# A change to a kernel

A Trainium2 kernel in raw Bass. Each change is traced through the code before it is run; then its result is given, and at the end why.

## The inputs

The reference program's inputs, by name, type and shape:

~~~text
x: float32 [12500, 48]
src: int32 [200000]
dst: int32 [200000]
edge_attr_16: float32 [200000, 16]
edge_weight: float32 [200000]
L1_gnn_W1: float32 [112, 128]
L1_gnn_b1: float32 [128]
L1_gnn_W2: float32 [128, 128]
L1_gnn_b2: float32 [128]
L1_gnn_W3: float32 [128, 48]
L1_gnn_b3: float32 [48]
L2_gnn_W: float32 [48, 48]
L2_gnn_b: float32 [48]
L3_gnn_W: float32 [48, 48]
L3_gnn_b: float32 [48]
L3_gnn_gamma: float32 [48]
L3_gnn_beta: float32 [48]
~~~

## The kernel

This version passes the check below. Parts that the changes do not touch are left out, as marked.

~~~python
from contextlib import ExitStack
import concourse.bass as bass
from concourse import mybir
P = 128
TILES = 8
SLOTS = 4
GROUP = P * TILES
WIN = 2 * P
F32 = mybir.dt.float32
BF16 = mybir.dt.bfloat16
FP8 = mybir.dt.float8e4
I32 = mybir.dt.int32
# ... lines 13 to 20 left out
CAP = 32
QB4 = P // CAP
NSRC = (18, 16, 16, 16, 16, 16)
NTILE = (18, 16, 16, 16, 16, 17)
OVR = 1
def build(nc, x, src, dst, edge_attr, edge_weight, W1, b1, W2, b2, W3, b3, L2_W, L2_b,
          L3_W, L3_b, gamma, beta, out):
    N, D = x.shape
# ... lines 29 to 41 left out
    HALF = TILES // 2
    HC = H + 1
    assert EREST % TILES == 0 and sum(NSRC) == NB and NB % 7 == 0
    NGRP = -(-NB // QB4)
    NSB = NB + 1
    SLOTW = NGRP * NSB
    NBATCH = len(NSRC)
    FIRST_TILE = [sum(NTILE[:b]) for b in range(NBATCH)]
    G_COLS = [n * P // 4 for n in NSRC]
# ... lines 51 to 55 left out
    with ctx:
        def sb(name, shape, dt=F32):
            return ctx.enter_context(nc.sbuf_tensor(name, shape, dt))
# ... lines 59 to 65 left out
        def stage():
            held, names = ExitStack(), {}
            def local(name):
                if name not in names:
                    names[name] = held.enter_context(nc.semaphore(name))
                return names[name]
# ... lines 72 to 126 left out
        banks = pb("banks", [P, 8, 512])
# ... lines 128 to 134 left out
        def clear(sems, gathers=()):
            for s in gathers:
                nc.gpsimd.dma_reset(range(s.num, s.num + 1))
            if gathers:
                nc.all_engine_barrier()
            for s in [*sems, *gathers]:
                nc.sync.sem_clear(s)
            nc.all_engine_barrier()
# ... lines 143 to 147 left out
        def load_nodes(eng, to, frm, done):
            n = 0
            eng.dma_start(to[:, 0:NFULL, :], frm[0:NFULL * P, :].rearrange("(b p) f -> p b f", p=P)).then_inc(done, 16)
            n += 16
            if NREST:
                eng.dma_start(to[0:NREST, NFULL, :], frm[NFULL * P:N, :]).then_inc(done, 16)
# ... lines 154 to 277 left out
        with nc.Block() as block:
            @block.sync
            def _(sp):
# ... lines 281 to 285 left out
                for to, frm in ( (W2_s, W2), (W3_s, W3), (L2_s, L2_W), (L3_s, L3_W)):
                    sp.dma_start(to[:, :], frm).then_inc(par, 16)
                    n += 16
                for to, frm in ((b1_c, b1), (b2_c, b2)):
                    sp.dma_start(to[:, :], frm.rearrange("(p a) -> p a", a=1)).then_inc(par, 16)
                    n += 16
                for to, frm in ((b3_r, b3), (l2b_r, L2_b), (l3b_r, L3_b), (gam_r, gamma), (bet_r, beta)):
                    sp.dma_start(to[:, :], frm.rearrange("(a f) -> a f", a=1).broadcast_to([P, frm.shape[0]])).then_inc(par, 16)
# ... lines 294 to 324 left out
        held, local = stage()
# ... lines 326 to 349 left out
        with nc.Block() as block:
# ... lines 351 to 372 left out
            def _(act):
                with act.Fori(0, NG // 2) as t:
                    for j in range(4):
# ... lines 376 to 379 left out
                        if u == 0:
                            act.wait_ge(ranked, n + START)
                            nc.scalar.copy(carry[0:1, 1, :], totals[0][0:1, :]).then_inc(carried_in, 1)
                        else:
                            blk = act.value_load(base_blk[0:1, bass.ds(g, 1)], min_val=0, max_val=NB - 1)
                            nxt = act.value_load(base_blk[0:1, bass.ds(g + 1, 1)], min_val=0, max_val=NB - 1)
                            nc.scalar.copy(counts[0:1, bass.ds(blk * NB, KEYS)], totals[1][0:1, :]).then_inc(count_kept, 1)
                            act.wait_ge(count_kept, t * 2 + (j // 2 + 1))
                            act.wait_ge(ranked, n + START)
                            nc.scalar.copy(carry[0:1, 0, :], counts[0:1, bass.ds(nxt * NB, KEYS)]).then_inc(carried_in, 1)
            @block.vector
            def _(dve):
# ... lines 392 to 399 left out
                def turn(t, last):
                    for j in range(4):
                        g, u, h = t * 2 + j // 2, j % 2, j // 2
                        n = t * 4 + j
                        dve.wait_ge(read_out, n + 2)
                        if j < 2 or not last:
                            make_hot(t * 2 + (j + 2) // 2, (j + 2) % 4)
                        dve.wait_ge(ranked, n + (START + 1))
                        for k in range(HALF):
                            m = nc.vector.tensor_tensor_reduce(out=picked_rank[:, k, :], in0=ranks[u][:, k // 2, k % 2 * KEYS:(k % 2 + 1) * KEYS],
                                                               in1=by_key[:, j, k, :], scale=1.0, scalar=0.0, op0=ALU.mult, op1=ALU.add,
                                                               accum_out=rank_now[:, h, u * HALF + k:u * HALF + k + 1])
                        m.then_inc(read_out, 1)
                        if u:
                            dve.wait_ge(read_out, n + 3)
                            nc.vector.tensor_copy(rk[:, bass.ds(g, 1), :].rearrange("p a k -> p (a k)"), rank_now[:, h, :]).then_inc(rank_kept, 1)
# ... lines 416 to 426 left out
        with nc.Block() as block:
# ... lines 428 to 487 left out
            def _(pe):
# ... lines 489 to 494 left out
                nc.tensor.matmul(banks[:, 4, 0:2], ones[:, :], chk_rank[:, 0:2], start=True, stop=True).then_inc(k_flag, 1)
# ... lines 496 to 501 left out
        def aggregate_block(weighted):
            TG = SLOTS
            turns = NG // TG
            idx_ready, hot_ready, gathered, summed = (slot_sems(f"agg_{n}") for n in ("idx", "onehot", "gathered", "summed"))
            step, window, taken, added, scaled, high, rest, middle, parts_ready = (
                sem(f"agg_{n}") for n in ("step", "window", "slot_taken", "added", "scaled", "high", "rest", "middle", "parts"))
            nstep = 2 if weighted else 1
            with nc.Block() as block:
# ... lines 510 to 512 left out
                def _(act):
                    def set_indices(t, j):
                        l, u, n = at(t, j)
                        act.wait_ge(summed[u], n + 1)
                        nc.scalar.copy(idx[:, u, :], src_i[:, bass.ds(l, 1), :].rearrange("p a k -> p (a k)")).then_inc(idx_ready[u], 1)
                    for j in range(SLOTS - 1):
                        set_indices(0, j)
                    with act.Fori(0, turns) as t:
                        for j in range(TG):
# ... lines 522 to 525 left out
                            else:
                                act.wait_ge(gathered[u], n * (16 * TILES) + 16 * TILES)
                            nc.scalar.copy(parts48[:, u, :, 0:D], msg[:, u, :, :]).then_inc(high, 1)
                            act.wait_ge(rest, l + 1)
                            nc.scalar.copy(parts48[:, u, :, D:2 * D], msg[:, u, :, :]).then_inc(middle, 1)
                @block.gpsimd
                def _(pool):
# ... lines 533 to 537 left out
                    def gather(u, k):
                        pool.indirect_dma_start(
                            out=msg[:, u, k, :], out_offset=None, in_=table,
                            in_offset=bass.IndirectOffsetOnAxis(ap=idx[:, u, k:k + 1], axis=0),
                        ).then_inc(gathered[u], 16)
                    with pool.Fori(0, turns) as t:
                        for j in range(TG):
                            claim(t, j)
                            for k in range(TILES):
                                gather(j % SLOTS, k)
                @block.vector
                def _(dve):
# ... lines 550 to 555 left out
                    def make_onehots(t, j):
# ... lines 557 to 561 left out
                        if weighted:
# ... lines 563 to 565 left out
                    def add_sums(t, j):
                        l, u, n = at(t, j)
                        blk = dve.value_load(base_blk[0:1, bass.ds(l, 1)], min_val=0, max_val=NB - 1)
                        here = acc[:, bass.ds(blk * D, 2 * D)].rearrange("p (a f) -> p a f", a=2)
                        dve.wait_ge(summed[u], n + 2)
                        for c in range(3):
                            dve.wait_ge(added, l * 3 + (c + START))
                            nc.vector.tensor_tensor(here, here, ps[u % 2][:, :, c * D:(c + 1) * D], ALU.add).then_inc(added, 1)
                    make_onehots(0, 0)
                    with dve.Fori(0, turns) as t:
                        for j in range(TG):
                            l, u, n = at(t, j)
                            make_onehots(t, j + 1)
                            if weighted:
                                dve.wait_ge(gathered[u], n * (16 * TILES) + 16 * TILES)
# ... lines 581 to 585 left out
                            nc.vector.tensor_tensor(msg[:, u, :, :], msg[:, u, :, :], parts48[:, u, :, 0:D], ALU.subtract).then_inc(rest, 1)
# ... lines 587 to 592 left out
                def _(pe):
# ... lines 594 to 596 left out
                    with pe.Fori(0, turns) as t:
# ... lines 598 to 607 left out
            clear([*idx_ready, *hot_ready, *summed, step, window, taken, added, scaled, high, rest, middle, parts_ready], gathered)
        def aggregate_all(weighted):
            with nc.Fori(0, sweeps):
                aggregate_block(weighted)
        def count_sources():
            keys = onehot_b[:, 0, :, 0:2 * P].rearrange("p k (a e) -> p k a e", a=2)
            held, local = stage()
            shown, counted, step = (local(f"count_{n}") for n in ("shown", "counted", "step"))
            with nc.Block() as block:
                @block.vector
                def _(dve):
                    nc.vector.memset(outdeg[:, :], 0.0).then_inc(step, 1)
                    dve.sem_inc(counted, 1)
                    with dve.Fori(0, NG) as g:
# ... lines 622 to 628 left out
                def _(pe):
                    with pe.Fori(0, NG) as g:
# ... lines 631 to 635 left out
            clear([shown, counted, step])
            held.close()
        accD_raw = arena[:, 0:NGRP * QB4 * D]
        accD = accD_raw[:, 0:NB * D].rearrange("p (b f) -> p b f", f=D)
# ... lines 640 to 647 left out
        def end_hop():
            with nc.Block() as block:
# ... lines 650 to 657 left out
                def _(act):
                    nc.scalar.copy(fcur[:, NB // 2:NB, :], accD[:, NB // 2:NB, :]).then_inc(kept_acc, 1)
                    act.wait_ge(kept_acc, 2)
                    nc.scalar.copy(accD[:, NB // 2:NB, :], f01[:, NB // 2:NB, :])
# ... lines 662 to 666 left out
            clear([kept_acc, hop_store])
        def place_slots():
            held, local = stage()
            slots = part(0, NGRP * QB4 * NSB)
# ... lines 671 to 675 left out
            prepared, valued_a, value_picked, free_seen = (local(f"place_{n}") for n in ("prepared", "valued_a", "value_picked", "free_seen"))
            values = [part(23756 + u * TILES * P, TILES * P).rearrange("p (k v n) -> p k v n", k=TILES, v=2) for u in range(2)]
            tile_hot, row_hot, valued, summed, placed = (local(f"place_{n}") for n in ("tile_hot", "row_hot", "valued", "summed", "placed"))
            with nc.Block() as block:
                @block.scalar
                def _(act):
                    with act.Fori(0, NG // 2) as t:
                        for u in range(2):
# ... lines 684 to 686 left out
                            nc.scalar.copy(value_now[:, u, :], slot_val[:, bass.ds(g, 1), HALF:TILES, :].rearrange("p a k v -> p (a k v)")).then_inc(value_picked, 1)
# ... lines 688 to 696 left out
                def _(dve):
# ... lines 698 to 714 left out
                    def add_slots(g, u):
                        blk = dve.value_load(base_blk[0:1, bass.ds(g, 1)], min_val=0, max_val=NB - 1)
                        here = slots[:, bass.ds(blk * NSB, NSB)]
                        dve.wait_ge(summed, g + 3)
                        dve.wait_ge(placed, g + 3)
                        nc.vector.tensor_tensor(here, here, banks[:, u, 0:NSB], ALU.add).then_inc(placed, 1)
# ... lines 721 to 728 left out
                    def turn(g, u, more):
                        if more:
                            make_rows(g + 2, u)
                        add_slots(g, u)
                        if more:
                            make_values(g + 2, u)
                            make_tiles(g + 2, u)
# ... lines 736 to 739 left out
                    with dve.Fori(0, NG // 2 - 1) as t:
                        turn(t * 2, 0, True)
                        turn(t * 2 + 1, 1, True)
                    turn(NG - 2, 0, False)
                    turn(NG - 1, 1, False)
                @block.tensor
                def _(pe):
                    pe.sem_inc(summed, 2)
                    with pe.Fori(0, NG // 2) as t:
                        for u in range(2):
# ... lines 750 to 754 left out
                            for k in range(TILES):
                                m = nc.tensor.matmul(banks[:, u, 0:NSB], values[u][:, k, :, :].rearrange("p v n -> p (v n)"), by_tile[u][:, k, :],
                                                     start=k == 0, stop=k == TILES - 1)
                            m.then_inc(summed, 1)
            clear([prepared, valued_a, value_picked, free_seen, tile_hot, row_hot, valued, summed, placed])
            plane = [part(9900 + i * SLOTW, SLOTW) for i in range(4)]
            slots_v = slots.rearrange("p (d q s) -> p d q s", q=QB4, s=NSB)
# ... lines 762 to 764 left out
            moved, m_zero, d_step = local("slots_moved"), local("slots_zeroed"), local("decode_step")
            with nc.Block() as block:
                def move(eng, v):
                    n = 0
                    for q in range(QB4):
                        rows = slice(q * CAP, (q + 1) * CAP)
                        for h in range(2):
                            frm = slots_v[(v * 2 + h) * CAP:(v * 2 + h + 1) * CAP, :, :, :]
                            to = plane[v * 2 + h].rearrange("p (d s) -> p d s", s=NSB)[rows, :, :]
                            if h == 0:
                                eng.dma_start(to, frm[:, :, q, :]).then_inc(moved, 16)
                            elif q:
                                eng.dma_start(to, frm[:, :, q - 1, :]).then_inc(moved, 16)
                            else:
                                eng.dma_start(to[:, 1:NGRP, :], frm[:, 0:NGRP - 1, QB4 - 1, :]).then_inc(moved, 16)
# ... lines 780 to 788 left out
                def _(dve):
# ... lines 790 to 796 left out
                    dve.wait_ge(moved, 16 * 4 * QB4)
# ... lines 798 to 811 left out
                    link(nc.vector.tensor_copy(part(28900 + P, NGRP), ov[1]))
# ... lines 813 to 818 left out
            clear([moved, m_zero, d_step])
            packed = part(4950, ROW_COLS)
            hot_src = [part(25686 + u * 1152, 1152, BF16) for u in range(2)]
            turned = [banks[:, 3 * u:3 * u + 3, :].rearrange("p a n -> p (a n)").bitcast(BF16) for u in range(2)]
            src_hot, turned_done, g_kept, s_hot = (local(f"pack_{n}") for n in ("src_hot", "turned", "g_kept", "s_hot"))
            sent = [local(f"pack_sent{b}") for b in range(NBATCH)]
            hi_key = part(28900 + P, NGRP)
            hi_hot = part(28900 + 2 * P, NB // 2 + 1, BF16)[:, 0:NB]
            deg_zero = local("degrees_zeroed")
            sent_seen, both_seen = (local(f"pack_{n}") for n in ("sent_seen", "both_seen"))
            ACT_B = NBATCH - 1
# ... lines 830 to 832 left out
            negated, s_far, s_hot_a = (local(f"pack_{n}") for n in ("negated", "s_far", "s_hot_a"))
# ... lines 834 to 843 left out
            with nc.Block() as block:
                @block.vector
                def _(dve):
                    nc.vector.memset(degrees, 0.0).then_inc(deg_zero, 1)
                    with dve.Fori(0, NGRP) as d:
                        for b in range(NBATCH):
                            at = bass.ds(d * NSB + FIRST_TILE[b], NTILE[b])
                            dve.wait_ge(turned_done, d * NBATCH + (b + 1))
# ... lines 852 to 857 left out
                    dve.wait_ge(turned_done, NGRP * NBATCH + 2)
                    nc.vector.tensor_copy(outdeg[:, :], degrees)
                @block.tensor
                def _(pe):
# ... lines 862 to 864 left out
                    with pe.Fori(0, NGRP) as d:
                        for b in range(NBATCH):
                            pe.wait_ge(src_hot, d * NBATCH + (b + 1))
                            pe.wait_ge(g_kept, d * NBATCH + (b + 1))
# ... lines 869 to 878 left out
                def _(act):
                    act.sem_inc(s_hot_a, 1)
                    with act.Fori(0, NGRP) as d:
# ... lines 882 to 886 left out
                        for b in range(NBATCH):
                            for i in range(b * 3, min(b * 3 + 3, NTILE[ACT_B])):
                                m = nc.scalar.activation(far[:, i * P:(i + 1) * P], iota_b[:, 0:P], ACT.Abs, bias=neg_key[:, i:i + 1])
                            m.then_inc(s_far, 1)
                            act.wait_ge(turned_done, d * NBATCH + (b + 3))
                            act.wait_ge(sent[b], d * 16 + 16)
                            act.sem_inc(sent_seen, 1)
                            g_part = packed[:, BATCH_AT[b]:BATCH_AT[b] + G_COLS[b]].bitcast(FP8)
                            for i in range(0, NSRC[b], 8):
                                n = min(8, NSRC[b] - i)
                                m = nc.scalar.copy(g_part[:, i * P:(i + n) * P], turned[b % 2][:, i * P:(i + n) * P], saturate=True)
                            m.then_inc(g_kept, 1)
                        act.wait_ge(s_far, d * NBATCH + NBATCH)
                        act.sem_inc(sent_seen, 1)
                        nc.scalar.activation(s_part(ACT_B), far, ACT.Relu, bias=1.0, scale=-1.0).then_inc(s_hot_a, 1)
                @block.sync
                def _(sp):
                    for b in range(NBATCH):
                        sp.sem_inc(sent[b], 16)
                    with sp.Fori(0, NGRP) as d:
                        for b in range(NBATCH):
                            sp.wait_ge(g_kept, d * NBATCH + (b + 3))
                            sp.sem_inc(both_seen, 1)
                            if b == ACT_B:
                                sp.wait_ge(s_hot_a, d + 2)
                            else:
                                sp.wait_ge(s_hot, d * (NBATCH - 1) + (b + 1))
                            sp.sem_inc(both_seen, 1)
                            sp.dma_start(gs[bass.ds(d * P, P), BATCH_AT[b]:BATCH_AT[b] + BATCH_COLS[b]],
                                         packed[:, BATCH_AT[b]:BATCH_AT[b] + BATCH_COLS[b]]).then_inc(sent[b], 16)
                    for b in range(NBATCH):
# ... lines 918 to 923 stand in the diff
        x_low = part(9600, 2400, BF16)
# ... lines 925 to 930 stand in the diff
        assert MP_AT + 3 * 3 * MT * D <= RING_AT and RING_AT + NBATCH * max(BATCH_COLS) <= A_END
        def spmm(x_raw, frm, again):
            held, local = stage()
# ... lines 934 to 941 stand in the diff
                return slice(c * XBL * D, (c + 1) * XBL * D)
            with nc.Block() as block:
                @block.sync
                def _(sp):
                    def fetch(d, b):
                        sp.dma_start(ring[b], gs[bass.ds(d * P, P), BATCH_AT[b]:BATCH_AT[b] + BATCH_COLS[b]]).then_inc(ring_in[b], 16)
                    for b in range(NBATCH):
                        fetch(0, b)
                    if again:
                        sp.wait_ge(x_taken, XCH)
                        sp.dma_start(table_v, xc_raw[:, 0:NB * D].rearrange("p (b f) -> p b f", f=D)).then_inc(x_stored, 16)
                    with sp.Fori(1, NGRP) as d:
                        for b in range(NBATCH):
                            sp.wait_ge(s_done, d * NBATCH + (b - NBATCH + 1 + 3))
                            sp.sem_inc(slot_seen, 1)
                            fetch(d, b)
                def bank_tiles(b, h):
                    n = NTILE[b] - NSRC[b] if h == H_SPLIT - 1 else 0
                    per = NSRC[b] // 2
                    if H_SPLIT == 2:
                        return slice(h * per, h * per + per + n), banks[:, 2 * (b % 2) + h, 0:(per + n) * D].rearrange("p (t f) -> p t f", f=D)
                    return slice(0, NSRC[b]), banks[:, 2 * (b % 2):2 * (b % 2) + 2, 0:per * D].rearrange("p h (t f) -> p h t f", f=D)
                def as_bank(v):
                    return v if H_SPLIT == 2 else v.rearrange("p (h t) f -> p h t f", h=2)
                @block.scalar
                def _(act):
# ... lines 968 to 974 stand in the diff
                            act.sem_inc(top_seen, 1)
                            for h in range(H_SPLIT):
                                tiles, bank = bank_tiles(b, h)
                                if NTILE[b] > NSRC[b] and h == H_SPLIT - 1:
                                    act.wait_ge(ov_done, d + (1 + OVR))
                                    act.sem_inc(top_seen, 1)
                                act.wait_ge(m_done, n * H_SPLIT + (h + 1))
                                m = nc.scalar.copy(as_bank(mp_b[:, b % 3, 0, tiles, :, 1]), bank)
# ... lines 983 to 995 stand in the diff
                                pool.wait_ge(r_done, n * H_SPLIT + 3 * H_SPLIT)
                                nc.gpsimd.tensor_tensor(mp[:, b % 3, 2, 0:NTILE[b], :], mp[:, b % 3, 1, 0:NTILE[b], :],
                                                        mp_b[:, b % 3, 1, 0:NTILE[b], :, 1], ALU.subtract).then_inc(lo_done, 1)
                                if b == 2:
                                    if again:
                                        pool.wait_ge(x_stored, 16)
                                    pool.wait_ge(ov_done, t * OVR + (i + 1))
                                    nc.gpsimd.tensor_copy(idx_now[:, i:i + 1], idx_ov[:, bass.ds(t * OVR + i, 1)]).then_inc(ov_picked, 1)
                                    pool.wait_ge(ov_picked, t * OVR + (i + 1))
                                    pool.sem_inc(ov_seen, 1)
                                    pool.indirect_dma_start(
# ... lines 1007 to 1026 stand in the diff
                            d = t * OVR + i
                            for b in range(NBATCH):
                                n = d * NBATCH + b
                                r, g, e = b % 3, NSRC[b], NTILE[b]
                                half = g // 2
                                at = d * NSB + FIRST_TILE[b]
                                dve.wait_ge(g_done, n + 1)
                                if e > g:
                                    dve.wait_ge(ov_in[i], t * 16 + 16)
                                    nc.vector.tensor_scalar(banks[:, 2 * (b % 2) + 1, half * D:(half + 1) * D], ov_rows[:, i, :], wslot[:, bass.ds(at + g, 1)], None,
                                                            ALU.mult).then_inc(ov_done, 1)
                                for h in range(H_SPLIT):
                                    if H_SPLIT == 2:
                                        bank = banks[:, 2 * (b % 2) + h, 0:half * D].rearrange("p (t f) -> p t f", f=D)
                                        w = wslot[:, bass.ds(at + h * half, half)].unsqueeze(2).broadcast_to([P, half, D])
                                    else:
                                        bank = banks[:, 2 * (b % 2):2 * (b % 2) + 2, 0:half * D].rearrange("p h (t f) -> p h t f", f=D)
                                        w = wslot[:, bass.ds(at, g)].rearrange("p (h t) -> p h t", h=2).unsqueeze(3).broadcast_to([P, 2, half, D])
                                    nc.vector.tensor_tensor(bank, bank, w, ALU.mult).then_inc(m_done, 1)
                                for h in range(H_SPLIT):
                                    tiles, bank = bank_tiles(b, h)
                                    dve.wait_ge(top_done, n * H_SPLIT + (h + 1))
                                    m = nc.vector.tensor_tensor(as_bank(mp[:, r, 1, tiles, :]), bank, as_bank(mp_b[:, r, 0, tiles, :, 1]), ALU.subtract)
# ... lines 1050 to 1063 stand in the diff
                        pe.wait_ge(ring_in[b], d * 16 + 16)
                        pe.wait_ge(r_done, (d * NBATCH + (b + 1)) * H_SPLIT)
                        pe.sem_inc(g_seen, 1)
                        hot = ring[b][:, 0:G_COLS[b]].bitcast(FP8)
                        half = NSRC[b] // 2
                        for i in range(NSRC[b]):
                            s = FIRST_TILE[b] + i
                            if i == 0 or s % XBL == 0:
                                pe.wait_ge(x_ready, s // XBL + 1)
                            cols = slice(s * D, (s + 1) * D)
                            to = banks[:, 2 * (b % 2) + i // half, i % half * D:(i % half + 1) * D]
                            for c, x_part in enumerate((x_split[:, cols, 1], rest_split[:, cols, 1], x_low[:, cols])):
                                m = nc.tensor.matmul(to, hot[:, i * P:(i + 1) * P], x_part, start=c == 0, stop=c == 2)
                        m.then_inc(g_done, 1)
                    def scatter(d, b):
# ... lines 1079 to 1085 stand in the diff
                                rows = slice(q * CAP, (q + 1) * CAP)
                                m = nc.tensor.matmul(banks[:, 4 + q, 0:3 * D], hot[rows, i * P:(i + 1) * P], mp_b[rows, b % 3, :, i, :, 1],
                                                     start=b == 0 and i == 0, stop=b == NBATCH - 1 and i == NTILE[b] - 1)
                        m.then_inc(s_done, 1)
                    pe.sem_inc(s_done, 3)
                    gather(0, 0)
                    gather(0, 1)
                    with pe.Fori(0, NGRP - 1) as d:
                        for b in range(NBATCH):
                            gather(d + (b + 2) // NBATCH, (b + 2) % NBATCH)
                            scatter(d, b)
                    for b in range(NBATCH):
# ... lines 1098 to 1104 stand in the diff
                spmm(x_raw, accD_raw, False)
            with nc.Else():
                aggregate_all(False)
        start_hop()
        with nc.If(fast_ok == 1):
            place_slots()
            with nc.Block() as block:
                @block.vector
                def _(dve):
                    nc.vector.tensor_copy(accD, fcur)
                    nc.vector.memset(accD_raw[:, NB * D:NGRP * QB4 * D], 0.0)
            with nc.Fori(0, HOPS):
                spmm(xc_raw, f01_raw, True)
            with nc.Block() as block:
                @block.vector
                def _(dve):
                    nc.vector.tensor_copy(fcur, accD)
        with nc.Else():
            with nc.Fori(0, HOPS):
                aggregate_all(True)
                end_hop()
            count_sources()
        x_again, x_in_again = sem("x_again"), sem("x_in_again")
        with nc.Block() as block:
            @block.vector
            def _(dve):
                nc.vector.memset(f01[:, NB - 1, :], 0.0).then_inc(x_again, 1)
                nc.vector.memset(acc[:, 0:(NB + 1) * (D + 1)], 0.0)
# ... lines 1133 to 1141 left out
        def layernorm(x, y, to):
# ... lines 1143 to 1168 left out
            clear([step, sq, rt])
        layernorm(f01, fcur[:, :, :], xc[:, :, :])
        def store_both(frm):
            s, r = sem("table_stored_again"), sem("rows_stored")
            with nc.Block() as block:
                @block.sync
                def _(sp):
                    sp.dma_start(table_v, frm).then_inc(s, 16)
# ... lines 1177 to 1181 left out
            clear([s, r])
        def store_table(frm):
            s = sem("table_stored_again")
            with nc.Block() as block:
                @block.sync
                def _(sp):
                    sp.dma_start(table_v, frm).then_inc(s, 16)
                    sp.wait_ge(s, 16)
            clear([s])
        store_both(xc[:, :, :])
        HQ = HALF * P
        HD = D + 1
        P3 = 3 * HD
        assert KS == HC2
        AT = SLOTS * TILES * KS
        HT = AT + SLOTS * TILES * DE
        rows = f01_raw[:, 0:AT].rearrange("p (u k f) -> p u k f", u=SLOTS, k=TILES)
        attr = f01_raw[:, AT:HT].rearrange("p (u k f) -> p u k f", u=SLOTS, k=TILES)
        assert HT <= NGRP * QB4 * D
        l1_at = [A_TMP]
        def l1_part(n, dt=F32):
            l1_at[0] += n
            assert l1_at[0] <= A_END
            return part(l1_at[0] - n, n, dt)
        hot = l1_part(SLOTS * TILES * WIN // 2, BF16).rearrange("p (u k n) -> p u k n", u=SLOTS, k=TILES)
# ... lines 1207 to 1211 left out
        rest = l1_part(2 * HALF * D).rearrange("p (q k f) -> p q k f", q=2, k=HALF)
# ... lines 1213 to 1220 left out
        psM = banks[:, 5, 0:HALF * D].rearrange("p (k f) -> p k f", k=HALF)
        totals = [banks[:, 0:2, 0:P3], banks[:, 6:8, 0:P3]]
        gathered, attr_in, dst_in, xwin_in, idx_ready = (slot_sems(f"l1_{n}") for n in ("gathered", "attr", "dst", "xwin", "idx"))
        (window, taken, dloc_ready, attr_placed, hotT_ready, hot_ready, transposed, rowsT_ready, lin1, h1T_ready, lin2, h2T_ready,
         mapped, hi_ready, rest_ready, mid_ready, lo_ready, summed_q, added, folded) = (
            sem(f"l1_{n}") for n in ("window", "taken", "dloc", "attr_placed", "hotT", "onehot", "transposed", "rowsT", "lin1", "h1T", "lin2",
                                     "h2T", "mapped", "hi", "rest", "mid", "lo", "summed", "added", "folded"))
# ... lines 1228 to 1230 left out
        assert NT > 2
        def when(eng, s, n):
            if not isinstance(n, int) or n > 0:
                eng.wait_ge(s, n)
        def live(q):
            return not isinstance(q, int) or 0 <= q < 2 * NG
        def half_steps(eng, step, looped, last):
            def turn(q0, g0, t0):
                for i in range(QT):
                    step(i, lambda lag: (q0(i - lag), g0((i - lag) // 2), t0((i - lag) // QT)))
            turn(lambda n: n, lambda n: n, lambda n: n)
            with eng.Fori(0, looped) as t:
                turn(lambda n: t * QT + (QT + n), lambda n: t * SLOTS + (SLOTS + n), lambda n: t + (1 + n))
            for tt in range(looped + 1, NT):
                turn(lambda n: tt * QT + n, lambda n: tt * SLOTS + n, lambda n: tt + n)
# ... lines 1246 to 1252 left out
        with nc.Fori(0, sweeps1):
            with nc.Block() as block:
                @block.sync
                def _(sp):
# ... lines 1257 to 1273 left out
                    with sp.Fori(0, NT - 2) as t:
# ... lines 1275 to 1286 left out
                def _(pool):
                    with pool.Fori(0, NT) as t:
                        for u in range(SLOTS):
# ... lines 1290 to 1292 left out
                            for k in range(TILES):
                                pool.indirect_dma_start(
                                    out=rows[:, u, k, 0:D], out_offset=None, in_=table,
                                    in_offset=bass.IndirectOffsetOnAxis(ap=idx[:, u, k:k + 1], axis=0),
                                ).then_inc(gathered[u], 16)
                @block.scalar
                def _(act):
                    def set_indices(g, u):
                        nc.scalar.copy(idx[:, u, :], src_i[:, bass.ds(g, 1), :].rearrange("p a k -> p (a k)")).then_inc(idx_ready[u], 1)
                    for u in range(SLOTS):
                        set_indices(u, u)
                    def step(i, at):
                        q3, q2, q1, (q, g, t) = at(3)[0], at(2)[0], at(1)[0], at(0)
                        now, other = i % 2, (i + 1) % 2
                        if live(q3):
                            when(act, mapped, q3 + 1)
                            when(act, summed_q, q3 - 1)
                            nc.scalar.copy(parts[:, other, :, 0:D], psM).then_inc(hi_ready, 1)
# ... lines 1311 to 1314 left out
                        if live(q3):
                            when(act, rest_ready, q3 + 1)
                            nc.scalar.copy(parts[:, other, :, HD:HD + D], rest[:, other, :, :]).then_inc(mid_ready, 1)
# ... lines 1318 to 1321 left out
                        if live(q):
                            when(act, transposed, q + (FREE + 1))
                            when(act, lin1, q - 1)
                            nc.scalar.copy(rowsT[:, now, :], psT).then_inc(rowsT_ready, 1)
# ... lines 1326 to 1329 left out
                def _(dve):
# ... lines 1331 to 1356 left out
                    def make_onehots(q, g, t, u):
                        when(dve, attr_in[u], t * 16 + 16)
                        when(dve, transposed, q + 2)
                        nc.vector.tensor_copy(rows[:, u, :, D:KS], attr[:, u, :, :]).then_inc(attr_placed, 1)
# ... lines 1361 to 1363 left out
                        for k in range(TILES):
                            m = nc.vector.tensor_scalar(hot[:, u, k, :], iota_b[:, :], dloc[:, u, k:k + 1], None, ALU.is_equal)
                        m.then_inc(hot_ready, 1)
                    def step(i, at):
                        q3, next_half, next_group, done = at(3)[0], at(-1), at(-2), at(7)
                        now, other = i % 2, (i + 1) % 2
                        if live(q3):
                            when(dve, hi_ready, q3 + 1)
                            when(dve, lo_ready, q3 - 1)
                            nc.vector.tensor_tensor(rest[:, other, :, :], psM, parts[:, other, :, 0:D], ALU.subtract).then_inc(rest_ready, 1)
# ... lines 1374 to 1377 left out
                        if live(q3):
                            when(dve, mid_ready, q3 + 1)
                            nc.vector.tensor_tensor(parts[:, other, :, 2 * HD:2 * HD + D], rest[:, other, :, :], parts[:, other, :, HD:HD + D],
                                                    ALU.subtract).then_inc(lo_ready, 1)
                        if live(done[0]) and now:
# ... lines 1383 to 1387 left out
                            here = acc[:, bass.ds(blk * HD, 2 * HD)].rearrange("p (a f) -> p a f", a=2)
                            when(dve, added, g + 1)
                            nc.vector.tensor_tensor(here, here, gsum, ALU.add).then_inc(folded, 1)
# ... lines 1391 to 1394 left out
                def _(pe):
                    pe.sem_inc(transposed, FREE)
                    def step(i, at):
# ... lines 1398 to 1413 left out
                        if live(q):
                            u = i // 2
                            if not now:
                                pe.wait_ge(gathered[u], t * (16 * TILES) + 16 * TILES)
# ... lines 1418 to 1422 left out
                            for k in range(HALF):
                                m = nc.tensor.transpose(psT[0:KS, k * P:(k + 1) * P], rows[:, u, HALF * now + k, :], ident[:, :])
                            m.then_inc(transposed, 1)
                        if live(q4):
# ... lines 1427 to 1431 left out
                            for k in range(HALF):
                                for h in range(2):
                                    m = nc.tensor.matmul(totals[v][:, h, :], hot[:, u, HALF * now + k, h * P:(h + 1) * P], parts[:, now, k, :],
# ... lines 1435 to 1437 left out
            clear([*attr_in, *dst_in, *xwin_in, *idx_ready, window, taken, dloc_ready, attr_placed, hotT_ready, hot_ready, transposed, rowsT_ready,
                   lin1, h1T_ready, lin2, h2T_ready, mapped, hi_ready, rest_ready, mid_ready, lo_ready, summed_q, added, folded], gathered)
        CH = 7
        TURNS = NB // CH
        assert NB % CH == 0 and TURNS % 2 == 0
        def node_linear(width, frm, weight, to):
# ... lines 1444 to 1448 left out
            def turns(eng, turn):
                if TURNS > 2:
                    with eng.Fori(0, TURNS // 2 - 1) as h:
                        turn(h * 2, 0, True)
                        turn(h * 2 + 1, 1, True)
                turn(TURNS - 2, 0, True)
                turn(TURNS - 1, 1, False)
            with nc.Block() as block:
                @block.vector
                def _(dve):
                    def turn(c, v, more):
                        if more:
                            dve.wait_ge(turned, c + 1)
                            dve.sem_inc(carried, 1)
                            nc.vector.tensor_copy(stage, frm((c + 1) * CH, CH)).then_inc(staged, 1)
                        dve.wait_ge(mapped, c + 3)
                        dve.sem_inc(carried, 1)
                        nc.vector.tensor_copy(to(c * CH, CH), ps[0][:, v, 0:CH * D].rearrange("p (c f) -> p c f", c=CH)).then_inc(placed, 1)
                    nc.vector.tensor_copy(stage, frm(0, CH)).then_inc(staged, 1)
                    turns(dve, turn)
                @block.tensor
                def _(pe):
# ... lines 1471 to 1475 left out
                    def turn(c, v, more):
                        if more:
                            pe.wait_ge(staged, c + 2)
                            pe.wait_ge(kept, c + 1)
                            transposes(1 - v)
                        pe.wait_ge(kept, c + 2)
                        pe.wait_ge(placed, c + 1)
                        for b in range(CH):
                            m = nc.tensor.matmul(ps[0][:, v, b * D:(b + 1) * D], stageT[v][:, b * P:(b + 1) * P], weight[:, :], start=True, stop=True)
                        m.then_inc(mapped, 1)
# ... lines 1486 to 1490 left out
                    turns(pe, turn)
                @block.scalar
                def _(act):
                    def turn(c, v, more):
                        act.wait_ge(turned, c + 1)
                        act.wait_ge(mapped, c + 1)
                        m = nc.scalar.copy(stageT[v][:, 0:F * P], ps[1 + v][0:width, 0, 0:F * P])
                        if CH > F:
                            m = nc.scalar.copy(stageT[v][:, F * P:CH * P], ps[1 + v][0:width, 1, 0:(CH - F) * P])
                        m.then_inc(kept, 1)
# ... lines 1501 to 1632 left out
~~~

## The check

Each version is built for the chip and then run in the instruction-level simulator with its race detector on. The run must end, and the outputs must be finite and agree with the reference within bounds. A version can fail by a data race, a semaphore race, a deadlock, NaN or inf, wrong values, a read of memory that it has not written, or a refusal by the build. The simulator fills memory that was never written with NaN and refuses most reads of bytes that still belong to an earlier tile.

## Change 1, to the kernel above

~~~diff
--- before.py
+++ after.py
@@ -918,6 +918,8 @@
                         sp.wait_ge(sent[b], 16 * NGRP + 16)
             clear([negated, s_far, s_hot_a, deg_zero, sent_seen, both_seen, src_hot, turned_done, g_kept, s_hot, *sent])
             held.close()
+        group_sums = sb("group_sums", [P, QB4 * 3 * D])
+        sums = group_sums[:, :].rearrange("p (q c f) -> p q c f", q=QB4, c=3)
         XCH = 7
         XBL = NB // XCH
         x_rest = part(4800, 4800)
@@ -925,6 +927,7 @@
         RING_AT, MP_AT = 19776, 12000
         MT = max(NTILE)
         H_SPLIT = 2
+        COPY_AFTER = 0
         mp = part(MP_AT, 3 * 3 * MT * D).rearrange("p (r c t f) -> p r c t f", r=3, c=3, t=MT)
         mp_b = part(MP_AT, 3 * 3 * MT * D, BF16).rearrange("p (r c t f two) -> p r c t f two", r=3, c=3, t=MT, two=2)
         ring = [part(RING_AT + b * max(BATCH_COLS), BATCH_COLS[b]) for b in range(NBATCH)]
@@ -934,8 +937,8 @@
             x_split = x_raw.bitcast(BF16).rearrange("p (n two) -> p n two", two=2)
             rest_split = x_rest.bitcast(BF16).rearrange("p (n two) -> p n two", two=2)
             x_taken, x_resting, x_ready, x_stored = (local(f"mul_{n}") for n in ("x_taken", "x_rest", "x_ready", "x_stored"))
-            top_seen, top_done, slot_seen, ov_seen, g_seen, ov_picked, g_done, s_done, m_done, r_done, lo_done, evac, ov_done = (
-                local(f"mul_{n}") for n in ("top_seen", "top_done", "slot_seen", "overflow_seen", "gather_seen", "overflow_picked", "gathered", "scattered", "weighted", "rest", "low", "evacuated", "overflow"))
+            added_up, add_seen, top_seen, top_done, slot_seen, ov_seen, g_seen, ov_picked, g_done, s_done, m_done, r_done, lo_done, evac, ov_done = (
+                local(f"mul_{n}") for n in ("added_up", "add_seen", "top_seen", "top_done", "slot_seen", "overflow_seen", "gather_seen", "overflow_picked", "gathered", "scattered", "weighted", "rest", "low", "evacuated", "overflow"))
             ring_in = [local(f"mul_ring_in{b}") for b in range(NBATCH)]
             ov_in = [local(f"mul_ov_in{u}") for u in range(OVR)]
             def chunk(c, n=D):
@@ -968,7 +971,12 @@
                     if again:
                         for c in range(XCH):
                             nc.scalar.copy(x_raw[:, chunk(c)], accD_raw[:, chunk(c)]).then_inc(x_taken, 1)
-                    with act.Fori(0, NGRP) as d:
+                    def copy_sums(d):
+                        act.wait_ge(s_done, d * NBATCH + 3)
+                        act.wait_ge(added_up, d * 3)
+                        act.sem_inc(top_seen, 1)
+                        nc.scalar.copy(group_sums[:, :].rearrange("p (q f) -> p q f", q=QB4), banks[:, 4:8, 0:3 * D]).then_inc(evac, 1)
+                    def turn(d, first):
                         for b in range(NBATCH):
                             n = d * NBATCH + b
                             act.wait_ge(s_done, n + 1)
@@ -983,13 +991,20 @@
                                 if H_SPLIT == 1 and NTILE[b] > NSRC[b]:
                                     m = nc.scalar.copy(mp_b[:, b % 3, 0, NSRC[b], :, 1], banks[:, 2 * (b % 2) + 1, NSRC[b] // 2 * D:(NSRC[b] // 2 + 1) * D])
                                 m.then_inc(top_done, 1)
+                                if b == 1 and h == COPY_AFTER and not first:
+                                    copy_sums(d)
+                    act.sem_inc(evac, 1)
+                    turn(0, True)
+                    with act.Fori(1, NGRP) as d:
+                        turn(d, False)
+                    copy_sums(NGRP)
                 @block.gpsimd
                 def _(pool):
                     for c in range(XCH):
                         pool.wait_ge(x_resting, c + 1)
                         nc.gpsimd.tensor_tensor(x_low[:, chunk(c)], x_rest[:, chunk(c)], rest_split[:, chunk(c), 1], ALU.subtract).then_inc(x_ready, 1)
                     pool.sem_inc(ov_done, OVR)
-                    with pool.Fori(0, NGRP // OVR) as t:
+                    def turn(t):
                         for i in range(OVR):
                             for b in range(NBATCH):
                                 n = t * (OVR * NBATCH) + (i * NBATCH + b)
@@ -1007,20 +1022,23 @@
                                         out=ov_rows[:, i, :], out_offset=None, in_=table,
                                         in_offset=bass.IndirectOffsetOnAxis(ap=idx_now[:, i:i + 1], axis=0),
                                     ).then_inc(ov_in[i], 16)
+                    with pool.Fori(0, NGRP // OVR) as t:
+                        turn(t)
                 @block.vector
                 def _(dve):
-                    def evacuate(d):
-                        here = accD_raw[:, bass.ds(d * (QB4 * D), QB4 * D)].rearrange("p (q f) -> p q f", q=QB4)
-                        start = frm[:, bass.ds(d * (QB4 * D), QB4 * D)].rearrange("p (q f) -> p q f", q=QB4)
-                        for c in range(3):
-                            if c:
-                                dve.wait_ge(evac, d * 3 + (c + 3))
-                            nc.vector.tensor_tensor(here, here if c else start, banks[:, 4:8, c * D:(c + 1) * D], ALU.add).then_inc(evac, 1)
                     for c in range(XCH):
                         if again:
                             dve.wait_ge(x_taken, c + 1)
                         nc.vector.tensor_tensor(x_rest[:, chunk(c)], x_raw[:, chunk(c)], x_split[:, chunk(c), 1], ALU.subtract).then_inc(x_resting, 1)
-                    dve.sem_inc(evac, 3)
+                    def add_up(d, c):
+                        here = accD_raw[:, bass.ds((d - 1) * (QB4 * D), QB4 * D)].rearrange("p (q f) -> p q f", q=QB4)
+                        start = frm[:, bass.ds((d - 1) * (QB4 * D), QB4 * D)].rearrange("p (q f) -> p q f", q=QB4)
+                        if c == 0:
+                            dve.wait_ge(evac, d + 1)
+                        dve.wait_ge(added_up, d * 3 + c)
+                        dve.sem_inc(add_seen, 1)
+                        nc.vector.tensor_tensor(here, here if c else start, sums[:, :, c, :], ALU.add).then_inc(added_up, 1)
+                    dve.sem_inc(added_up, 3)
                     dve.sem_inc(r_done, 2 * H_SPLIT)
                     def turn(t, first):
                         for i in range(OVR):
@@ -1050,14 +1068,13 @@
                                     if H_SPLIT == 1 and e > g:
                                         m = nc.vector.tensor_tensor(mp[:, r, 1, g, :], banks[:, 2 * (b % 2) + 1, half * D:(half + 1) * D], mp_b[:, r, 0, g, :, 1], ALU.subtract)
                                     m.then_inc(r_done, 1)
-                                if b == 1 and not (first and i == 0):
-                                    dve.wait_ge(s_done, d * NBATCH + 3)
-                                    evacuate(d - 1)
+                                if b >= 3 and not first:
+                                    add_up(d, b - 3)
                     turn(0, True)
                     with dve.Fori(1, NGRP // OVR) as t:
                         turn(t, False)
-                    dve.wait_ge(s_done, NGRP * NBATCH + 3)
-                    evacuate(NGRP - 1)
+                    for c in range(3):
+                        add_up(NGRP, c)
                 @block.tensor
                 def _(pe):
                     def gather(d, b):
@@ -1079,7 +1096,7 @@
                         n = d * NBATCH + b
                         pe.wait_ge(lo_done, n + 1)
                         if b == 0:
-                            pe.wait_ge(evac, d * 3 + 3)
+                            pe.wait_ge(evac, d + 1)
                         hot = ring[b][:, G_COLS[b]:BATCH_COLS[b]].bitcast(BF16)
                         for i in range(NTILE[b]):
                             for q in range(QB4):
@@ -1098,7 +1115,7 @@
                         if b + 2 < NBATCH:
                             gather(NGRP - 1, b + 2)
                         scatter(NGRP - 1, b)
-            clear([x_taken, x_resting, x_ready, x_stored, top_seen, top_done, slot_seen, ov_seen, g_seen, ov_picked, g_done, s_done, m_done, r_done, lo_done, evac, ov_done, *ring_in], ov_in)
+            clear([x_taken, x_resting, x_ready, x_stored, added_up, add_seen, top_seen, top_done, slot_seen, ov_seen, g_seen, ov_picked, g_done, s_done, m_done, r_done, lo_done, evac, ov_done, *ring_in], ov_in)
             held.close()
         def aggregate_counted(x_raw):
             with nc.If(fast_ok == 1):
~~~

### Trace

1. Hunks in order.
- (a) Adds SBUF tensor `group_sums` [P, QB4*3*D] with view `sums` (q c f).
- (b) `COPY_AFTER = 0`.
- (c) New semaphores `added_up` and `add_seen`.
- (d) ScalarE: adds `copy_sums(d)`, reading banks 4..7, writing `group_sums` and incrementing `evac`. Group 0 is peeled, with `act.sem_inc(evac, 1)` before it and `copy_sums(NGRP)` at the end.
- (e) GpSimd: the loop body becomes `turn(t)`.
- (f) VectorE: `evacuate` is replaced by `add_up(d, c)`, with `dve.sem_inc(added_up, 3)`, calls at b = 3, 4, 5 and three calls at the end.
- (g) PE: scatter's wait becomes `evac >= d + 1`.
- (h) `clear` gains the two new names.

2. Shapes. NB = sum(NSRC) = 98, so NGRP = ceil(98/4) = 25. `x_rest` has 4800 columns, which matches 25*4*D with D = 48 (the name `parts48` agrees). `group_sums` is then 4*3*48 = 576 fp32, or 2304 bytes per partition. The copy's output is viewed as [P, 4, 144] and its input `banks[:, 4:8, 0:3 * D]` is [P, 4, 144], so they match. Scatter writes `banks[:, 4 + q, 0:3 * D]` from `mp_b[rows, b % 3, :, i, :, 1]`, part c outer and feature inner, so column c*48+f holds part c. `sums` splits each q's 144 columns in the same order, and `sums[:, :, c, :]` is the old `banks[:, 4:8, c * D:(c + 1) * D]`.

3. Is the copy legal? The Trainium skill's PSUM page lets ScalarE read PSUM, and its advanced-details page says trn2 can read several PSUM banks in one instruction. Source and destination are both fp32. Each scatter matmul has stationary operand `hot[rows, i * P:(i + 1) * P]`, 128 columns, so all 128 partitions of the 144 columns are written before the copy reads them. `add_up` now reads only SBUF, and both inputs are full-partition tensors.

4. Does `copy_sums(d)` read finished sums? `pe.sem_inc(s_done, 3)` plus one per scatter gives 3 + 6d once groups 0..d-1 are scattered. The wait is `s_done >= d * NBATCH + 3`: d=1 needs 9, after scatter(0,5); d=12 needs 75; d=25 needs 153, the last scatter. The increment sits on the matmul itself, so it marks completion.

5. Can PE overwrite banks 4..7 during the copy? Scatter(d,0) waits `evac >= d + 1`. `evac` is 1 after ScalarE's initial increment and d+1 after copies 1..d. Scatter(0,0) needs 1; scatter(1,0) needs 2, which is copy_sums(1); scatter(24,0) needs 25, which is copy_sums(24). Gather writes only banks `2 * (b % 2) + i // half`, that is 0..3. The removed DVE reads were the only other printed accesses to banks 4..7 in this block. No bank conflict remains, and `start=True` comes after the read.

6. Can `group_sums` be overwritten before its adds? `added_up` starts at 3 and gains 3 per group. `copy_sums(d)` waits for 3d: copy 1 needs 3, the initial value; copy 2 needs 6, after add_up(1,2); copy 25 needs 75, after add_up(24,2), issued in DVE turn 24 at b=5. Ordered.

7. Do the adds read a finished copy and a finished `here`? add_up(d,0) waits `evac >= d + 1`, the completion of copy d. c = 1 and 2 follow on the same engine with no further copy possible (step 6). The self-wait `added_up >= d*3 + c` gives: add_up(1,0) needs 3, add_up(1,1) needs 4, add_up(12,2) needs 38, add_up(25,2) needs 77. The count before each is 3 + 3(d-1) + c, exactly the same, so the previous add has landed. That wait is needed, since the VectorE page says DRAIN does not make a same-engine read-after-write safe. Columns are (d-1)*192: 0 for d=1, and 4608..4799 for d=25, in bounds. Group 0 has no call in turn 0 and is added in turn 1, so all 25 are covered once.

8. Does any earlier reader of `accD_raw` suffer? With `again`, ScalarE copies it to `x_raw`, and DVE waits `x_taken` up to XCH before its turns. With `again` false, `frm` is `accD_raw`, and c = 0 reads and writes the same slice in one add, at matching positions. Closed by `dve.wait_ge(x_taken, c + 1)` and the unchanged expression `here if c else start`.

9. Is there a cycle? ScalarE at (d,1), h=0 stops for scatter(d-1,5). PE before that scatter runs gather(d,1), whose wait `r_done >= (6d+2)*2` against an initial 4 needs 6d batches, all of group d-1. Those needed only earlier ScalarE copies. For d=1 that is 16 = 4 + 12, six batches. Scatter(0,5) then needs `lo_done` 6, which GpSimd gives after `r_done >= 5*2 + 6 = 16`. GpSimd's stop at b=2 needs `ov_done >= t + 1`, met by DVE's previous (t-1, 5). ScalarE's own (1,1) h=0 copy needs gather(1,1), issued before scatter(0,5).

10. The other direction: PE does gather(d,2), needing batch (d,0) rested, then scatter(d,0), needing copy_sums(d). ScalarE finishes (d,0) before reaching that copy. DVE at (d,1) may wait for `top_done` on h=1, which follows the copy; of DVE's work the copy waits only for add_up(d-1,2), earlier on DVE. At b=3, add_up(d,0) needs copy d, issued at ScalarE's b=1. At the end, copy_sums(25) needs scatter(24,5), and the closing PE loop depends on neither it nor add_up(25). No cycle.

11. Semaphore overshoot. `evac` goes from d+1 to d+2 only after copy d+1, which needs scatter(d,5), after PE's wait, and add_up(d,2), after DVE's wait. `added_up` leaves 3d only after copy d, hence after ScalarE's wait. `s_done` cannot leave 6d+3 until scatter(d,0), which needs copy d. Each semaphore is incremented by one engine alone: `evac` by ScalarE, `added_up` by DVE, with the initial increments first. `top_seen` and `add_seen` have no printed waiter.

12. Clearing. `added_up` and `add_seen` are in the list, so each HOPS trip starts at zero. The last `added_up` increment (78) has no waiter inside the block. The clear follows the block's end; how that end drains is not printed. Other printed blocks, such as `nc.vector.tensor_copy(fcur, accD)` with no increment at all, leave their data to that end as well, so a missing drain would show beyond this change.

13. Semaphore supply. `spmm` now holds 4 + 15 + 6 + 1 = 26 local semaphores. `place_slots`, run just before the first `spmm`, holds at least 4 + 5 + 3 + 4 + 6 + 1 + 2 + 3 = 28 before closing. The peak does not rise there.

14. GpSimd's `turn(t)` has the same body and is called under the same `Fori(0, 25)`. ScalarE's turn(0, True) uses integer d: waits `s_done` 1..6, `ov_done` 2, `m_done` 1..12, as before.

15. Space. The growth is 2304 bytes per partition. The sizes of the arena and of the permanent tensors are left out, so the total cannot be formed and the risk stays open but small.

16. Weighing. No data fault, cycle or miscount was found. The riskiest new access is ScalarE's read of banks 4..7 against scatter(d,0), closed by `pe.wait_ge(evac, d + 1)`; reuse of the single `group_sums` buffer is closed by `act.wait_ge(added_up, d * 3)`. What remains is the unseen SBUF total. The forecast is a pass.

Verdict before the run: it passes the check (chance of passing: 86 in 100).

### Result

The version passed the check. It also gave the right result on a Trainium2 chip.

## Why change 1 passed

A near version failed with a data race:

~~~text
PsumBankConflict: PSUM bank conflict (core 0): DVE READ(banks) and the earlier PE WRITE(banks) both use PSUM bank 4, partitions 0-31, and nothing orders them: the earlier instruction is PE instruction #14859 and engine DVE is only synchronized with PE instructions through #14790.
Prior Instruction I-3765 :  PE Matmult out=[dt.float32@banks_set+2192:[[4096, 128], [1, 144]]] in=[dt.bfloat16@arena_set+25633:[[60288, 32], [1728, 3], [2, 48]], dt.bfloat16@arena_set+42880:[[60288, 32], [1, 128]]] start_tensor_calc=False stop_tensor_calc=False tile_size=(32, 128) tile_position=(0, 0) 
[cut]
~~~

From that version to this one (the hunks that bear on the fault; 3 others are left out):

~~~diff
--- before.py
+++ after.py
@@ -919,9 +919,8 @@
             clear([negated, s_far, s_hot_a, deg_zero, sent_seen, both_seen, src_hot, turned_done, g_kept, s_hot, *sent])
             held.close()
-        assert (NGRP - 1) % 2 == 0
+        group_sums = sb("group_sums", [P, QB4 * 3 * D])
+        sums = group_sums[:, :].rearrange("p (q c f) -> p q c f", q=QB4, c=3)
         XCH = 7
         XBL = NB // XCH
-        def pairs(eng, end):
-            return nc.Fori(0, end, engines=(eng.engine,), hint_back_edge=True)
         x_rest = part(4800, 4800)
         x_low = part(9600, 2400, BF16)
@@ -972,5 +972,10 @@
                         for c in range(XCH):
                             nc.scalar.copy(x_raw[:, chunk(c)], accD_raw[:, chunk(c)]).then_inc(x_taken, 1)
-                    with act.Fori(0, NGRP) as d:
+                    def copy_sums(d):
+                        act.wait_ge(s_done, d * NBATCH + 3)
+                        act.wait_ge(added_up, d * 3)
+                        act.sem_inc(top_seen, 1)
+                        nc.scalar.copy(group_sums[:, :].rearrange("p (q f) -> p q f", q=QB4), banks[:, 4:8, 0:3 * D]).then_inc(evac, 1)
+                    def turn(d, first):
                         for b in range(NBATCH):
                             n = d * NBATCH + b
@@ -987,4 +992,11 @@
                                     m = nc.scalar.copy(mp_b[:, b % 3, 0, NSRC[b], :, 1], banks[:, 2 * (b % 2) + 1, NSRC[b] // 2 * D:(NSRC[b] // 2 + 1) * D])
                                 m.then_inc(top_done, 1)
+                                if b == 1 and h == COPY_AFTER and not first:
+                                    copy_sums(d)
+                    act.sem_inc(evac, 1)
+                    turn(0, True)
+                    with act.Fori(1, NGRP) as d:
+                        turn(d, False)
+                    copy_sums(NGRP)
                 @block.gpsimd
                 def _(pool):
@@ -1011,20 +1023,23 @@
                                         in_offset=bass.IndirectOffsetOnAxis(ap=idx_now[:, i:i + 1], axis=0),
                                     ).then_inc(ov_in[i], 16)
+                    with pool.Fori(0, NGRP // OVR) as t:
+                        turn(t)
                 @block.vector
                 def _(dve):
-                    def evacuate(d, odd):
-                        here = accD_raw[:, bass.ds(d * (QB4 * D), QB4 * D)].rearrange("p (q f) -> p q f", q=QB4)
-                        start = frm[:, bass.ds(d * (QB4 * D), QB4 * D)].rearrange("p (q f) -> p q f", q=QB4)
-                        for c in range(3):
-                            if c:
-                                dve.wait_ge(evac, d * 3 + (c + 3))
-                            nc.vector.tensor_tensor(here, here if c else start, banks[:, 4:8, odd * 3 * D + c * D:odd * 3 * D + (c + 1) * D], ALU.add).then_inc(evac, 1)
                     for c in range(XCH):
                         if again:
                             dve.wait_ge(x_taken, c + 1)
                         nc.vector.tensor_tensor(x_rest[:, chunk(c)], x_raw[:, chunk(c)], x_split[:, chunk(c), 1], ALU.subtract).then_inc(x_resting, 1)
-                    dve.sem_inc(evac, 3)
+                    def add_up(d, c):
+                        here = accD_raw[:, bass.ds((d - 1) * (QB4 * D), QB4 * D)].rearrange("p (q f) -> p q f", q=QB4)
+                        start = frm[:, bass.ds((d - 1) * (QB4 * D), QB4 * D)].rearrange("p (q f) -> p q f", q=QB4)
+                        if c == 0:
+                            dve.wait_ge(evac, d + 1)
+                        dve.wait_ge(added_up, d * 3 + c)
+                        dve.sem_inc(add_seen, 1)
+                        nc.vector.tensor_tensor(here, here if c else start, sums[:, :, c, :], ALU.add).then_inc(added_up, 1)
+                    dve.sem_inc(added_up, 3)
                     dve.sem_inc(r_done, 2 * H_SPLIT)
-                    def turn(t, first, odd):
+                    def turn(t, first):
                         for i in range(OVR):
                             d = t * OVR + i
@@ -1054,13 +1069,11 @@
                                         m = nc.vector.tensor_tensor(mp[:, r, 1, g, :], banks[:, 2 * (b % 2) + 1, half * D:(half + 1) * D], mp_b[:, r, 0, g, :, 1], ALU.subtract)
                                     m.then_inc(r_done, 1)
-                                if b == 2 and not (first and i == 0):
-                                    dve.wait_ge(s_done, d * NBATCH + 3)
-                                    evacuate(d - 1, odd)
-                    turn(0, True, 1)
-                    with pairs(dve, (NGRP - 1) // 2) as t:
-                        turn(t * 2 + 1, False, 0)
-                        turn(t * 2 + 2, False, 1)
-                    dve.wait_ge(s_done, NGRP * NBATCH + 3)
-                    evacuate(NGRP - 1, (NGRP - 1) % 2)
+                                if b >= 3 and not first:
+                                    add_up(d, b - 3)
+                    turn(0, True)
+                    with dve.Fori(1, NGRP // OVR) as t:
+                        turn(t, False)
+                    for c in range(3):
+                        add_up(NGRP, c)
                 @block.tensor
                 def _(pe):
@@ -1080,14 +1093,14 @@
                                 m = nc.tensor.matmul(to, hot[:, i * P:(i + 1) * P], x_part, start=c == 0, stop=c == 2)
                         m.then_inc(g_done, 1)
-                    def scatter(d, b, odd):
+                    def scatter(d, b):
                         n = d * NBATCH + b
                         pe.wait_ge(lo_done, n + 1)
                         if b == 0:
-                            pe.wait_ge(evac, d * 3)
+                            pe.wait_ge(evac, d + 1)
                         hot = ring[b][:, G_COLS[b]:BATCH_COLS[b]].bitcast(BF16)
                         for i in range(NTILE[b]):
                             for q in range(QB4):
                                 rows = slice(q * CAP, (q + 1) * CAP)
-                                m = nc.tensor.matmul(banks[:, 4 + q, odd * 3 * D:(odd + 1) * 3 * D], hot[rows, i * P:(i + 1) * P], mp_b[rows, b % 3, :, i, :, 1],
+                                m = nc.tensor.matmul(banks[:, 4 + q, 0:3 * D], hot[rows, i * P:(i + 1) * P], mp_b[rows, b % 3, :, i, :, 1],
                                                      start=b == 0 and i == 0, stop=b == NBATCH - 1 and i == NTILE[b] - 1)
                         m.then_inc(s_done, 1)
@@ -1095,14 +1108,13 @@
                     gather(0, 0)
                     gather(0, 1)
-                    with pairs(pe, (NGRP - 1) // 2) as t:
-                        for odd in range(2):
-                            for b in range(NBATCH):
-                                gather(t * 2 + (odd + (b + 2) // NBATCH), (b + 2) % NBATCH)
-                                scatter(t * 2 + odd, b, odd)
+                    with pe.Fori(0, NGRP - 1) as d:
+                        for b in range(NBATCH):
+                            gather(d + (b + 2) // NBATCH, (b + 2) % NBATCH)
+                            scatter(d, b)
                     for b in range(NBATCH):
                         if b + 2 < NBATCH:
                             gather(NGRP - 1, b + 2)
-                        scatter(NGRP - 1, b, (NGRP - 1) % 2)
-            clear([x_taken, x_resting, x_ready, x_stored, top_seen, top_done, slot_seen, ov_seen, g_seen, ov_picked, g_done, s_done, m_done, r_done, lo_done, evac, ov_done, *ring_in], ov_in)
+                        scatter(NGRP - 1, b)
+            clear([x_taken, x_resting, x_ready, x_stored, added_up, add_seen, top_seen, top_done, slot_seen, ov_seen, g_seen, ov_picked, g_done, s_done, m_done, r_done, lo_done, evac, ov_done, *ring_in], ov_in)
             held.close()
         def aggregate_counted(x_raw):
~~~

The easiest place to break is banks 4 to 7, where PE accumulates group d's sums while another engine reads those of group d-1. `pe.wait_ge(evac, d + 1)` keeps them apart. `evac` starts at 1 and each `copy_sums` adds 1 on completion, so scatter(d, 0) starts only after copy d. That copy itself waits `s_done >= d * NBATCH + 3`, the end of scatter(d-1, 5). The slow three-part adds then read `group_sums`, which `act.wait_ge(added_up, d * 3)` protects.

The near version split each bank by column, `odd * 3 * D`, and waited only `evac >= d * 3`. With `dve.sem_inc(evac, 3)` first, that value is reached once groups 0 to d-2 are evacuated, so PE could write one half while DVE read group d-1 from the other. The message fits: `banks_set+2192` is 4*512 + 144, the odd half of bank 4, written by PE while DVE reads bank 4 unordered. The DVE read is likely `evacuate(d - 1, odd)` on the even half. Disjoint columns do not help: the message and the PSUM page of the Trainium skill both judge by bank and 32-partition quadrant, and the page reports an error and wrong data on silicon.

The trace in hindsight. The forecast was right. Step 5 decided it: scatter(1,0) needs `evac` 2 and scatter(24,0) needs 25, each the matching copy, and gather stays in banks 0 to 3. Step 6 closes reuse of the single buffer: 3 + 24*3 = 75 for copy 25. Step 2 inferred D = 48 from a size and a name; the message's `[1, 144]` confirms 3 * D = 144. Step 12 leaned on the unprinted block end and step 15 on an unprinted SBUF total; the pass settles that the 2304 bytes fit, and the checker accepts the block end. Step 13's 26 and at least 28 recount correctly; the build settles supply.

To carry over. When a PSUM accumulator is reused for the next group while another engine drains it, check that the writer's first wait covers the last read of that bank and quadrant; separate columns within the bank are not enough. If the drain moves to an SBUF copy, also check the wait that guards that buffer's reuse.
